# A change to a kernel

A Trainium2 kernel in raw Bass. Each change is traced through the code before it is run; then its result is given, and at the end why.

## The inputs

From the reference program:

~~~python
kernel_name = 'mk_adaln_attn_ffn_d1_seqx_r8_3f3c92'
~~~

The reference program's inputs, by name, type and shape:

~~~text
x: float32 [8, 128, 512]
itok_B_3_7: int32 [8]
itok_B_0_2: int32 [8]
L0_cond_weight: float32 [8, 512, 512]
L0_attn_Wq: float32 [512, 512]
L0_attn_Wk: float32 [512, 128]
L0_attn_Wv: float32 [512, 128]
L0_attn_Wo: float32 [512, 512]
L0_attn_cos: float32 [512, 16]
L0_attn_sin: float32 [512, 16]
L0_cond2_W: float32 [512, 512]
L0_cond2_lora_A: float32 [5, 512, 32]
L0_cond2_lora_B_w: float32 [512, 32]
L0_ffn_W_base: float32 [512, 512]
L0_ffn_b_base: float32 [512]
L0_ffn_W_router: float32 [8, 512]
L0_ffn_A: float32 [8, 16, 512]
L0_ffn_B: float32 [8, 512, 16]
~~~

## The kernel

This version passes the check below. Parts that the changes do not touch are left out, as marked.

~~~python
from contextlib import ExitStack
import concourse.bass as bass
from concourse import mybir
ALU = mybir.AluOpType
ACT = mybir.ActivationFunctionType
AX_X = mybir.AxisListType.X
AX_XY = mybir.AxisListType.XY
F32 = mybir.dt.float32
F32R = mybir.dt.float32r
U32 = mybir.dt.uint32
I32 = mybir.dt.int32
BF16 = mybir.dt.bfloat16
P = 128
MASKED = -3.0e38
def build_program(nc, x, x_t, cond_ids, lora_ids, cond_w_t, w_q, w_kv, w_o, cos, sin, w2, lora_a, lora_b,
                  base_t, base_bias, router_t, experts_a_t, experts_b, out):
    BATCH, T, D = x.shape
    assert T == P
    KT = D // P
    HD = cos.shape[1]
    KV = w_kv.shape[1] // 2
    GROUPS = KV // HD
    PER = D // KV
    HEADS = GROUPS * PER
    PAIRS = GROUPS // 2
    TILE = 2 * HD
    assert KV == P and TILE == 32 and PAIRS == 4 and PER == 4
    EXPERTS = router_t.shape[1]
    RANK = experts_a_t.shape[1] // EXPERTS
    LR = lora_a.shape[2]
    GATES = EXPERTS + EXPERTS * RANK
    NCOND, NLORA = cond_w_t.shape[0], lora_a.shape[0]
    QK = D + KV
    QKV = D + 2 * KV
    FFN = GATES + D
    HALF = FFN // 2
    LEFT = D - HALF
    SCORE_SCALE = float(HD) ** -0.5
    LORA_SCALE = 16 / 32
    MOE_SCALE = 32 / 16
    with ExitStack() as ctx:
        def sb(name, shape, dt=F32):
            return ctx.enter_context(nc.sbuf_tensor(name, shape, dt))
        def sem(name):
            return ctx.enter_context(nc.semaphore(name))
        assert P // LR == 4
        LOW_X, LOW_B, LOW_A = 1, 2, 3
        class Pair:
            def __init__(self, hi, lo):
                self.hi, self.lo = hi, lo
        def pair(name, shape):
            return Pair(sb(name + "_hi", shape, F32R), sb(name + "_lo", shape, F32R))
        bank = [ctx.enter_context(nc.psum_tensor(f"bank{i}", [P, 512], F32)) for i in range(8)]
        s_ps = bank[0:4]
        c_ps, d_ps, x_ps, y_ps = bank[4:8]
        SIDE = slice(D - P, D)
# ... lines 57 to 65 left out
        def part(at, size):
            return shared[:, at:at + KT * size].rearrange("p (k n) -> p k n", k=KT)
# ... lines 68 to 144 left out
        zeroed, tables_made, owns_made, sin_signed = (sem("zeroed"), sem("tables_made"), sem("owns_made"),
                                                      sem("sin_signed"))
# ... lines 147 to 153 left out
        c_done, c_copied, ct_done, ct_hi, ct_lo = (sem("c_done"), sem("c_copied"), sem("ct_done"), sem("ct_hi"),
                                                   sem("ct_lo"))
        q_done, kv_done, rope_q, rope_k, qk_ready, v_ready = (sem("q_done"), sem("kv_done"), sem("rope_q"),
                                                              sem("rope_k"), sem("qk_ready"), sem("v_ready"))
        qkt_done, q_hi, q_lo, k_hi, k_lo = sem("qkt_done"), sem("q_hi"), sem("q_lo"), sem("k_hi"), sem("k_lo")
        scored, maxed, max_split, max_t, max_spread = (sem("scored"), sem("maxed"), sem("max_split"), sem("max_t"),
# ... lines 160 to 171 left out
        FUSED = 2 * (KT + 1)
        ctx_ps = lambda r, e: ((c_ps, s_ps[0]) if r == LAST else (y_ps, c_ps) if r == LAST - 1 else (c_ps, d_ps))[e]
        attn_ps = lambda r: s_ps[1] if r == LAST else y_ps if r == LAST - 1 else x_ps
        max_ps = lambda t: d_ps if t == LAST else c_ps
        left_ps = lambda r: s_ps[2] if r == LAST else c_ps
        base_ps = lambda r: s_ps[0] if r == LAST else c_ps
        right_ps = lambda r: s_ps[3] if r == LAST else x_ps
        fused_cols = (slice(0, HALF), slice(HALF, FFN))
        fused_ps = lambda n: (c_ps if n % 2 and n < 8 else x_ps)[:, 0:HALF]
        four_times = lambda t: t[:, :, :].unsqueeze(2).broadcast_to([P, KT, P // LR, LR])
        f32 = lambda ap: ap.bitcast(F32)
        flat = lambda t: t[:, :, :].rearrange("p a b -> p (a b)")
        ROUNDS = range(1, BATCH - 1)
        LAST = BATCH - 1
        batch = lambda b: 0 <= b < BATCH
# ... lines 187 to 189 left out
        def _(sp):
            def load_condition(g):
                n = sp.value_load(ids[0:1, g:g + 1], min_val=0, max_val=NCOND - 1)
                if g == 1:
                    sp.wait_ge(cond_lo_first, KT)
                else:
                    sp.wait_ge(cond_lo, KT * (g - 1))
                sp.wait_ge(xt_lo, g)
                sp.dma_start(cond_raw[:, :, :],
                             cond_w_t[bass.ds(n, 1), :, :].rearrange("a (k p) o -> p (a k) o", p=P)
                             ).then_inc(cond_in, 16)
                sp.dma_start(xt_raw[:, :, :], x_t[g:g + 1, :, :].rearrange("a (k p) s -> p (a k) s", p=P)
                             ).then_inc(xt_in, 16)
            def load_batch(b):
                n = sp.value_load(ids[0:1, b + BATCH:b + BATCH + 1], min_val=0, max_val=NLORA - 1)
                if b > 0:
                    sp.wait_ge(a_lo, b)
                sp.dma_start(a_raw[:, :, :], lora_a[bass.ds(n, 1), :, :].rearrange("a (k p) r -> p (a k) r", p=P)
                             ).then_inc(a_in, 16)
                if b > 0:
                    sp.wait_ge(x1_ready, b)
                sp.dma_start(x_nat[:, :], x[b:b + 1, :, :].rearrange("a s d -> s (a d)")).then_inc(x_in, 16)
            def store(q):
                sp.wait_ge(out_ready, q + 1)
                sp.dma_start(out[q:q + 1, :, :].rearrange("a s d -> s (a d)"), out_sb[:, :]).then_inc(out_free, 16)
# ... lines 215 to 239 left out
            def later_weights():
                sp.dma_start(bias_row[:, :], base_bias.partition_broadcast(P)).then_inc(bias_in, 16)
                sp.dma_start(stage_c[:, :], experts_b).then_inc(b_in, 16)
                sp.wait_ge(w2_lo, KT)
                sp.dma_start(stage_b[:, :].rearrange("p (k n) -> p k n", k=KT),
                             w_o.rearrange("(k p) n -> p k n", p=P)).then_inc(o_in, 16)
# ... lines 246 to 264 left out
        def _(pool):
# ... lines 266 to 287 left out
            def split_xt(g):
                pool.wait_ge(xt_hi, g + 1)
                pool.tensor_tensor(xt.lo[:, :, :], xt_raw[:, :, :], f32(xt.hi[:, :, :]), ALU.subtract
                                   ).then_inc(xt_lo, 1)
            def split_condition(g, k):
                pool.wait_ge(cond_hi, KT * g + k + 1)
                pool.tensor_tensor(cond_w.lo[:, k, :], cond_raw[:, k, :], f32(cond_w.hi[:, k, :]), ALU.subtract
                                   ).then_inc(cond_lo, 1)
            def split_output():
                for k in range(KT):
                    pool.wait_ge(o_hi, k + 1)
                    pool.tensor_tensor(o_w.lo[:, k, :], stage_b[:, k * D:(k + 1) * D], f32(o_w.hi[:, k, :]),
                                       ALU.subtract).then_inc(o_lo, 1)
            def split_experts():
                pool.wait_ge(b_hi, 1)
                pool.tensor_tensor(moe_b.lo, stage_c[:, :], f32(moe_b.hi), ALU.subtract).then_inc(b_lo, 1)
            def split_a(b):
                pool.wait_ge(a_hi, b + 1)
                pool.tensor_tensor(lora_aw[:, :, LOW_A, :], a_raw[:, :, :], f32(lora_aw[:, :, 0, :]), ALU.subtract
                                   ).then_inc(a_lo, 1)
            def add_rotated(f, multiplied, at, w):
                pool.wait_ge(multiplied, f + 1)
                pool.tensor_tensor(qk[:, at:at + w], rope_a[:, at:at + w], rope_b[:, at:at + w], ALU.add
                                   ).then_inc(qk_ready, 1)
            def add_bias(r):
                if r == 0:
                    pool.wait_ge(bias_in, 16)
                pool.wait_ge(x1_ready, r + 1)
                if r > 0:
                    pool.wait_ge(out_ready, r)
                pool.tensor_tensor(x1_bias[:, :], x1[:, :], bias_row[:, :], ALU.add).then_inc(x1b_ready, 1)
            tables()
            split_xt(0)
            for f in range(2):
                split_condition(f + 1, 0)
                split_condition(f + 1, 1)
                add_rotated(f, rope_k, D, KV)
                add_rotated(f, rope_q, 0, D)
                split_condition(f + 1, 2)
                split_condition(f + 1, 3)
                split_xt(f + 1)
            for t in ROUNDS:
# ... lines 330 to 336 left out
                if batch(f):
                    add_rotated(f, rope_k, D, KV)
                    add_rotated(f, rope_q, 0, D)
                if prep:
# ... lines 341 to 349 left out
        def _(act):
            def copy(out, in_, scale=1.0):
                return nc.scalar.activation(out, in_, ACT.Copy, scale=scale)
            def split_xt(g):
                act.wait_ge(xt_in, 16 * (g + 1))
                copy(flat(xt.hi), flat(xt_raw)).then_inc(xt_hi, 1)
            def split_condition(g, ks):
                for k in ks:
                    if g == 0:
                        act.wait_ge(cond_first_in[k], 16)
                    else:
                        act.wait_ge(cond_in, 16 * g)
                    copy(cond_w.hi[:, k, :], cond_raw[:, k, :]).then_inc(cond_hi, 1)
            def split_qkv(k):
                act.wait_ge(qkv_in[k], 32)
                copy(qkv_w.hi[:, k, :], stage_a[:, k * QKV:(k + 1) * QKV]).then_inc(qkv_hi, 1)
            def split_rank():
                act.wait_ge(lb_in, 16)
                copy(lora_bw.hi[:, :, :, :], four_times(lora_b_raw)).then_inc(lb_hi, 1)
            def split_second(k):
                act.wait_ge(w2_in[k], 16)
                copy(w2_w.hi[:, k, :], stage_b[:, k * D:(k + 1) * D]).then_inc(w2_hi, 1)
            def split_ffn(k):
                act.wait_ge(ffn_in, 32)
                act.wait_ge(base_in[k], 16)
                copy(ffn_w.hi[:, k, :], stage_d[:, k * FFN:(k + 1) * FFN]).then_inc(ffn_hi, 1)
            def split_fused(n):
                act.wait_ge(fused, n + 1)
                to = lora_g[:, fused_cols[n % 2]] if n < 2 else fused_w.hi[:, n // 2 - 1, fused_cols[n % 2]]
                copy(to, fused_ps(n)).then_inc(fused_hi, 1)
            def split_output():
                act.wait_ge(o_in, 16)
                act.wait_ge(fused, FUSED)
                for k in range(KT):
                    copy(o_w.hi[:, k, :], stage_b[:, k * D:(k + 1) * D]).then_inc(o_hi, 1)
                act.wait_ge(b_in, 16)
                copy(moe_b.hi, stage_c[:, :]).then_inc(b_hi, 1)
            def split_a(b):
                act.wait_ge(a_in, 16 * (b + 1))
                if b > 0:
                    act.wait_ge(low_done, b)
                copy(lora_aw[:, :, 0:LOW_A, :], a_raw[:, :, :].unsqueeze(2).broadcast_to([P, KT, LOW_A, LR])
                     ).then_inc(a_hi, 1)
            def exp_top(q):
                act.wait_ge(gating, 6 * q + 4)
                nc.scalar.activation(top_exp[:, :], top_less[:, :], ACT.Exp).then_inc(top_exped, 1)
            def copy_c(f):
                act.wait_ge(c_done, f + 1)
                copy(turn[:, :], y_ps[:, :]).then_inc(c_copied, 1)
            def split_hidden(q):
                act.wait_ge(ht_done, q + 1)
                copy(hidden_t.hi, d_ps[:, SIDE]).then_inc(ht_hi, 1)
            def split_c(f):
                act.wait_ge(ct_done, f + 1)
                copy(flat(c_t.hi), y_ps[:, :]).then_inc(ct_hi, 1)
            def spread_maxima(t):
                if t > 0:
                    act.wait_ge(scored_t, 8 * t)
                act.wait_ge(max_t, t + 1)
                for p in range(PER):
                    last = copy(max_rows[:, p, :], max_ps(t)[:, SIDE], own_p[:, p:p + 1])
                last.then_inc(max_spread, 1)
            def split_context(r):
                act.wait_ge(ctx_normed, r + 1)
                copy(flat(ctx_t.hi), ctx_n[:, :]).then_inc(ctx_hi, 1)
            def copy_v(f):
                act.wait_ge(kv_done, f + 1)
                if f == 0:
                    act.wait_ge(zeroed, 9)
                v = d_ps[:, KV:2 * KV].rearrange("s (j e d) -> s j e d", e=2, d=HD)
                for e in range(2):
                    copy(v_ones[f % 2][e][:, :, 0, :], v[:, :, e, :]).then_inc(v_ready, 1)
            def split_qk(f):
                act.wait_ge(qkt_done, f + 1)
                if f == 0:
                    act.wait_ge(owns_made, 3)
                for e in range(2):
                    copy(k_pad[f % 2].hi[:, e, :], d_ps[:, SIDE], own_e[:, e:e + 1]).then_inc(k_hi, 1)
                copy(flat(q_t[f % 2].hi), y_ps[:, :], SCORE_SCALE).then_inc(q_hi, 1)
            def exp_scores(t, e):
                if t == 0:
                    act.wait_ge((qkv_lo, ffn_lo)[e], KT)
                if t > 0:
                    act.wait_ge(ctx_done, 2 * t - 1 + e)
                for j in range(PAIRS):
                    act.wait_ge(scored_t, 8 * t + PAIRS * e + j + 1)
                    nc.scalar.activation(probs_t[e][j], s_ps[j][:, :], ACT.Exp).then_inc(exped, 1)
            def split_x1(r):
                act.wait_ge(x1t_done, r + 1)
                copy(flat(x1_t.hi), attn_ps(r)[:, :]).then_inc(x1t_hi, 1)
            split_xt(0)
            split_rank()
            split_condition(0, range(KT))
            split_ffn(0)
            split_ffn(1)
            split_ffn(2)
            copy_c(0)
            split_ffn(3)
            split_c(0)
            for k in range(KT):
                split_second(k)
            split_fused(0)
            split_qkv(0)
            split_qkv(1)
            split_fused(1)
            split_qkv(2)
            split_qkv(3)
            split_fused(2)
            split_fused(3)
            split_condition(1, range(2))
            copy_v(0)
            split_condition(1, range(2, KT))
            split_fused(4)
            split_xt(1)
            split_fused(5)
            split_qk(0)
            split_fused(6)
            copy_c(1)
            split_fused(7)
            split_c(1)
            split_condition(2, range(KT))
            split_xt(2)
            copy_v(1)
            spread_maxima(0)
            exp_scores(0, 0)
            split_qk(1)
            split_fused(8)
            exp_scores(0, 1)
            split_fused(9)
            split_a(0)
            split_output()
            for t in ROUNDS:
                f, r, q, g = t + 1, t - 1, t - 2, t + 2
                prep = batch(f) and batch(g)
                if batch(q):
                    exp_top(q)
                if batch(f):
                    copy_c(f)
                if batch(q):
                    split_hidden(q)
                if batch(f):
                    split_c(f)
                if prep:
                    split_condition(g, range(KT))
                    split_xt(g)
                if batch(f):
                    copy_v(f)
                if batch(r):
                    split_context(r)
                if batch(t):
                    spread_maxima(t)
                if batch(t):
                    exp_scores(t, 0)
                if batch(f):
                    split_qk(f)
                if batch(r):
                    split_x1(r)
                if batch(t):
                    exp_scores(t, 1)
                if batch(t):
                    split_a(t)
            exp_top(LAST - 2)
            spread_maxima(LAST)
            split_context(LAST - 1)
            exp_scores(LAST, 0)
            split_hidden(LAST - 2)
            exp_scores(LAST, 1)
            split_x1(LAST - 1)
            split_context(LAST)
            split_a(LAST)
            exp_top(LAST - 1)
            split_hidden(LAST - 1)
            split_x1(LAST)
            exp_top(LAST)
            split_hidden(LAST)
        @block.vector
        def _(dve):
            def low_of(lo, value, hi):
                return nc.vector.tensor_tensor(lo, value, f32(hi), ALU.subtract)
            def owns():
                dve.wait_ge(tables_made, 1)
                nc.vector.tensor_reduce(own_e[:, :], ident[:, :].rearrange("r (j e d) -> r e j d", e=2, d=HD), AX_XY,
                                        ALU.add).then_inc(owns_made, 1)
                nc.vector.tensor_reduce(own_p[:, :], ident[:, :].rearrange("r (a p e) -> r p a e", p=PER, e=2), AX_XY,
                                        ALU.add).then_inc(owns_made, 1)
                nc.vector.tensor_reduce(own_max[:, :],
                                        ident[:, :].rearrange("r (j i e) -> r e j i", i=TILE // 2, e=2)
                                        [:, :, :, 0:2 * PER], AX_XY, ALU.add).then_inc(owns_made, 1)
                dve.wait_ge(owns_made, 3)
                for e in range(2):
                    nc.vector.tensor_copy(pick_max[e][:, :], own_max[:, e:e + 1].broadcast_to([P, P])
                                          ).then_inc(owns_made, 1)
                dve.wait_ge(tables_made, 2 + PAIRS)
                nc.vector.tensor_copy(ident_b[:, :], ident[:, :]).then_inc(owns_made, 1)
                nc.vector.tensor_copy(later_b[:, :, :], later[:, :, :]).then_inc(owns_made, 1)
            def split_condition(k):
                dve.wait_ge(cond_hi, k + 1)
                low_of(cond_w.lo[:, k, :], cond_raw[:, k, :], cond_w.hi[:, k, :]).then_inc(cond_lo_first, 1)
            def split_qkv(k):
                dve.wait_ge(qkv_hi, k + 1)
                low_of(qkv_w.lo[:, k, :], stage_a[:, k * QKV:(k + 1) * QKV], qkv_w.hi[:, k, :]).then_inc(qkv_lo, 1)
            def sign_sin():
                dve.wait_ge(tables_in, 32)
                nc.vector.tensor_scalar(rope_sin[:, 0:HD // 2], rope_sin[:, 0:HD // 2], -1.0, None, ALU.mult
                                        ).then_inc(sin_signed, 1)
            def split_rank():
                dve.wait_ge(lb_hi, 1)
                low_of(lora_bw.lo[:, :, :, :], four_times(lora_b_raw), lora_bw.hi[:, :, :, :]).then_inc(lb_lo, 1)
            def split_second(k):
                dve.wait_ge(w2_hi, k + 1)
                low_of(w2_w.lo[:, k, :], stage_b[:, k * D:(k + 1) * D], w2_w.hi[:, k, :]).then_inc(w2_lo, 1)
            def split_ffn(k):
                dve.wait_ge(ffn_hi, k + 1)
                low_of(ffn_w.lo[:, k, :], stage_d[:, k * FFN:(k + 1) * FFN], ffn_w.hi[:, k, :]).then_inc(ffn_lo, 1)
            def split_fused(n):
                dve.wait_ge(fused_hi, n + 1)
                cols = fused_cols[n % 2]
                if n < 2:
                    rows = slice(LOW_B * LR, (LOW_B + 1) * LR)
                    low_of(lora_g[rows, cols], fused_ps(n)[rows, :], lora_g[rows, cols]).then_inc(fused_lo, 1)
                else:
                    low_of(fused_w.lo[:, n // 2 - 1, cols], fused_ps(n), fused_w.hi[:, n // 2 - 1, cols]
                           ).then_inc(fused_lo, 1)
            def maxima(t, p):
                dve.wait_ge(scored, PER * t + (2 if p < 2 else PER))
                if t > 0 or p > 1:
                    dve.wait_ge(maxed, HEADS * t + 2 * PAIRS * (p - 1))
                nc.vector.memset(waited[0:1, p:p + 1], 0.0)
                for j in range(PAIRS):
                    for e in range(2):
                        at = (p % 2) * 2 * P + e * P
                        nc.vector.tensor_tensor_reduce(thrown[:, p % 2, j, e, :], s_ps[j][:, at:at + P], causal[:, :], -1.0,
                                                       -MASKED, ALU.add, ALU.min,
                                                       neg_max[:, j, 2 * p + e:2 * p + e + 1]).then_inc(maxed, 1)
            def split_maxima(t):
                if t > 0:
                    dve.wait_ge(max_t, t)
                dve.wait_ge(maxed, HEADS * (t + 1))
                nc.vector.tensor_copy(max_cols[:, :, 0, :].bitcast(F32R), neg_max[:, :, :]).then_inc(max_split, 1)
                dve.wait_ge(max_split, 2 * t + 1)
                nc.vector.tensor_tensor(max_cols[:, :, 1, :], neg_max[:, :, :], max_cols[:, :, 0, :], ALU.subtract
                                        ).then_inc(max_split, 1)
            def turn_context(r, e):
                dve.wait_ge(ctx_done, 2 * r + e + 1)
                if r > 0:
                    dve.wait_ge(ctx_scaled, 2 * r - 1 + e)
                nc.vector.transpose(turned[e][:, :, :, :].rearrange("q b s d -> q (b s d)"), ctx_ps(r, e)[:, :]
                                    ).then_inc(ctx_turned, 1)
            def scale_context(r, e):
                dve.wait_ge(ctx_turned, 2 * r + e + 1)
                nc.vector.reciprocal(inv_sum[:, e, :], turned[e][:, :, 1, 0]).then_inc(inverted, 1)
                dve.wait_ge(inverted, 2 * r + e + 1)
                if r > 0:
                    dve.wait_ge(ctx_normed, r)
                nc.vector.tensor_tensor(scaled[:, :, e, :], turned[e][:, :, 0, :],
                                        inv_sum[:, e, :].unsqueeze(2).broadcast_to([P, D // TILE, HD]), ALU.mult
                                        ).then_inc(ctx_scaled, 1)
            def turn_back(r):
                dve.wait_ge(ctx_scaled, 2 * (r + 1))
                if r > 0:
                    dve.wait_ge(ctx_lo, r)
                nc.vector.transpose(ctx_n[:, :], scaled[:, :, :, :].rearrange("q b e d -> q (b e d)")
                                    ).then_inc(ctx_normed, 1)
            def split_context(r):
                dve.wait_ge(ctx_hi, r + 1)
                low_of(flat(ctx_t.lo), ctx_n[:, :], flat(ctx_t.hi)).then_inc(ctx_lo, 1)
            def split_c(f):
                dve.wait_ge(ct_hi, f + 1)
                low_of(flat(c_t.lo), y_ps[:, :], flat(c_t.hi)).then_inc(ct_lo, 1)
            def rotate(f, src, at, n):
                half = HD // 2
                head = lambda tile, at: tile[:, at:at + n * HD].rearrange("s (h d) -> s h d", d=HD)
                tab = lambda tile, lo, w: tile[:, lo:lo + w].unsqueeze(1).broadcast_to([P, n, w])
                nc.vector.tensor_tensor(head(rope_a, at), head(src, 0), tab(rope_cos, 0, HD), ALU.mult)
                for to, frm in ((0, half), (half, 0)):
                    last = nc.vector.tensor_tensor(head(rope_b, at)[:, :, to:to + half],
                                                   head(src, 0)[:, :, frm:frm + half],
                                                   tab(rope_sin, to, half), ALU.mult)
                return last
            def rotate_q(f):
                dve.wait_ge(q_done, f + 1)
                if f == 0:
                    dve.wait_ge(sin_signed, 1)
                else:
                    dve.wait_ge(qkt_done, f)
                rotate(f, y_ps, 0, D // HD).then_inc(rope_q, 1)
            def rotate_k(f):
                dve.wait_ge(v_ready, 2 * (f + 1))
                if f == 0:
                    dve.wait_ge(sin_signed, 1)
                else:
                    dve.wait_ge(qkt_done, f)
                rotate(f, d_ps, D, GROUPS).then_inc(rope_k, 1)
            def split_k(f):
                dve.wait_ge(k_hi, 2 * (f + 1))
                for e in range(2):
                    nc.vector.scalar_tensor_tensor(k_pad[f % 2].lo[:, e, :], d_ps[:, SIDE], own_e[:, e:e + 1],
                                                   f32(k_pad[f % 2].hi[:, e, :]), ALU.mult, ALU.subtract
                                                   ).then_inc(k_lo, 1)
            def split_q(f):
                dve.wait_ge(q_hi, f + 1)
                nc.vector.scalar_tensor_tensor(flat(q_t[f % 2].lo), y_ps[:, :], SCORE_SCALE,
                                               f32(flat(q_t[f % 2].hi)), ALU.mult, ALU.subtract).then_inc(q_lo, 1)
            def add_x(r):
                dve.wait_ge(attn_done, r + 1)
                dve.wait_ge(x_in, 16 * (r + 1))
                if r > 0:
                    dve.wait_ge(x1b_ready, r)
                nc.vector.tensor_tensor(x1[:, :], attn_ps(r)[:, :], x_nat[:, :], ALU.add).then_inc(x1_ready, 1)
            def split_x1(r):
                dve.wait_ge(x1t_hi, r + 1)
                low_of(flat(x1_t.lo), attn_ps(r)[:, :], flat(x1_t.hi)).then_inc(x1t_lo, 1)
            def split_low(r):
                rows = slice(LOW_X * LR, (LOW_X + 1) * LR)
                dve.wait_ge(low_done, r + 1)
                nc.vector.tensor_scalar(low_t, d_ps[:, 0:P], LORA_SCALE, None, ALU.mult).then_inc(low_hi, 1)
                dve.wait_ge(low_hi, r + 1)
                nc.vector.scalar_tensor_tensor(low_rest[rows, :], d_ps[rows, 0:P], LORA_SCALE, f32(low_t[rows, :]),
                                               ALU.mult, ALU.subtract).then_inc(low_rested, 1)
                dve.wait_ge(low_rested, r + 1)
                nc.vector.scalar_tensor_tensor(low_t[rows, :], d_ps[rows, P:2 * P], LORA_SCALE, low_rest[rows, :],
                                               ALU.mult, ALU.add).then_inc(low_lo, 1)
            def choose_experts(q):
                n = 6 * q
                dve.wait_ge(gates_done, q + 1)
                nc.vector.tensor_copy(gates[:, :], left_ps(q)[:, 0:GATES]).then_inc(gating, 1)
                dve.wait_ge(gating, n + 1)
                nc.vector.tensor_reduce(neg_top[:, :], gates[:, 0:EXPERTS], AX_X, ALU.max, negate=True
                                        ).then_inc(gating, 1)
                nc.vector.max(top[:, :], gates[:, 0:EXPERTS]).then_inc(gating, 1)
                dve.wait_ge(gating, n + 3)
                nc.vector.tensor_scalar(top_less[:, :], top[:, 0:2], neg_top[:, 0:1], None, ALU.add
                                        ).then_inc(gating, 1)
                nc.vector.max_index(top_at[:, :], top[:, :], gates[:, 0:EXPERTS]).then_inc(gating, 1)
                dve.wait_ge(gating, n + 5)
                nc.vector.tensor_copy(top_no[:, :], top_at[:, 0:2]).then_inc(gating, 1)
            def add_x_base(q):
                dve.wait_ge(x1b_ready, q + 1)
                nc.vector.tensor_tensor(x1_bias[:, 0:LEFT], base_ps(q)[:, GATES:HALF], x1_bias[:, 0:LEFT], ALU.add
                                        ).then_inc(x_base_added, 1)
            def gate_hidden(q):
                n = 6 * q
                dve.wait_ge(top_exped, q + 1)
                nc.vector.tensor_reduce(top_sum[:, :], top_exp[:, :], AX_X, ALU.add).then_inc(hidden_ready, 1)
                dve.wait_ge(hidden_ready, n + 1)
                nc.vector.reciprocal(top_inv[:, :], top_sum[:, :]).then_inc(hidden_ready, 1)
                dve.wait_ge(hidden_ready, n + 2)
                nc.vector.tensor_scalar(top_w[:, :], top_exp[:, :], top_inv[:, 0:1], MOE_SCALE, ALU.mult, ALU.mult
                                        ).then_inc(hidden_ready, 1)
                dve.wait_ge(hidden_ready, n + 3)
                dve.wait_ge(gating, n + 6)
                for i in range(2):
                    last = nc.vector.tensor_scalar(pick[:, i, :], expert_no[:, :], top_no[:, i:i + 1],
                                                   top_w[:, i:i + 1], ALU.is_equal, ALU.mult)
# ... lines 704 to 711 left out
            def split_hidden(q):
                dve.wait_ge(ht_hi, q + 1)
                low_of(hidden_t.lo, d_ps[:, SIDE], hidden_t.hi).then_inc(ht_lo, 1)
            def add_out(q):
                dve.wait_ge(ffn_done, q + 1)
                dve.wait_ge(x_base_added, q + 1)
                dve.wait_ge(out_free, 16 * (q + 1))
                nc.vector.tensor_tensor(out_sb[:, LEFT:], right_ps(q)[:, 0:HALF], x1_bias[:, LEFT:], ALU.add)
                nc.vector.tensor_tensor(out_sb[:, 0:LEFT], right_ps(q)[:, HALF:D], x1_bias[:, 0:LEFT], ALU.add
                                        ).then_inc(out_ready, 1)
# ... lines 722 to 847 left out
        def _(pe):
            def with_high(out, lhs, rhs, cols):
                for k in range(KT):
                    nc.tensor.matmul(out, lhs.hi[:, k, :], rhs.hi[:, k, cols], start=(k == 0), stop=False)
                    nc.tensor.matmul(out, lhs.hi[:, k, :], rhs.lo[:, k, cols], start=False, stop=False)
            def with_low(out, lhs, rhs, cols, last=True):
                for k in range(KT):
                    mm = nc.tensor.matmul(out, lhs.lo[:, k, :], rhs.hi[:, k, cols], start=False,
                                          stop=(last and k == KT - 1))
                return mm
            def transposes(out, tile):
                for k in range(KT):
                    mm = nc.tensor.transpose(out[:, k * P:(k + 1) * P], tile[:, k * P:(k + 1) * P], ident[:, :])
                return mm
# ... lines 862 to 876 left out
            def transpose_maxima(t):
                pe.wait_ge(max_split, 2 * (t + 1))
                if t == 0:
                    pe.wait_ge(fused_lo, 8)
                if 0 < t < LAST:
                    pe.wait_ge(ctx_turned, 2 * t - 1)
                nc.tensor.transpose(max_ps(t)[:, SIDE], max_cols[:, :, :, :].rearrange("t j i h -> t (j i h)"), ident[:, :]
                                    ).then_inc(max_t, 1)
            def score_t(t, e):
                mask_t(t, e)
                passes_t(t, e)
                less_maxima(t, e)
            def mask_t(t, e):
                if e == 0:
                    pe.wait_ge(maxed, HEADS * (t + 1))
                    if t == 0:
                        pe.wait_ge(owns_made, 7)
                for j in range(PAIRS):
                    if e == 1:
                        pe.wait_ge(exped, 8 * t + j + 1)
                    for b in range(PAIRS):
                        nc.tensor.matmul(s_ps[j][tile_rows(b), :], ident_b[tile_rows(j), tile_rows(j)],
                                         later_b[tile_rows(j), b, :].unsqueeze(1).broadcast_to([TILE, PER, P]),
                                         start=True, stop=False)
            def passes_t(t, e):
                for key, query in passes(k_pad[t % 2], q_t[t % 2]):
                    for j in range(PAIRS):
                        nc.tensor.matmul(s_ps[j][:, :], key[tile_rows(j), e, :], query[tile_rows(j), :, :],
                                         start=False, stop=False)
            def less_maxima(t, e):
                if e == 0:
                    pe.wait_ge(max_spread, t + 1)
                for j in range(PAIRS):
                    nc.tensor.matmul(s_ps[j][:, :], pick_max[e][tile_rows(j), :], max_rows[tile_rows(j), :, :],
                                     start=False, stop=True).then_inc(scored_t, 1)
            def context(r, e):
                if e == 0:
                    pe.wait_ge(v_ready, 2 * (r + 1))
                    if r == LAST:
                        pe.wait_ge(ctx_turned, 2 * r)
                    elif r == LAST - 1:
                        pe.wait_ge(q_lo, BATCH)
                    elif r > 0:
                        pe.wait_ge(x_base_added, r)
                elif r == LAST - 1:
                    pe.wait_ge(x_base_added, r)
                elif 0 < r < LAST:
                    pe.wait_ge(ht_lo, r)
                    pe.wait_ge(low_lo, r)
                for j in range(PAIRS):
                    pe.wait_ge(exped, 8 * r + PAIRS * e + j + 1)
                    mm = nc.tensor.matmul(ctx_ps(r, e)[tile_rows(j), :], v_ones[r % 2][e][:, j, :, :], probs_t[e][j],
                                          start=True, stop=True)
                mm.then_inc(ctx_done, 1)
            def condition(f):
                pe.wait_ge(xt_hi, f + 1)
                pe.wait_ge(xt_lo, f + 1)
                if f > 0:
                    pe.wait_ge(q_lo, f)
                for k in range(KT):
                    if f == 0:
                        pe.wait_ge(cond_lo_first, k + 1)
                    else:
                        pe.wait_ge(cond_lo, KT * (f - 1) + k + 1)
                    nc.tensor.matmul(y_ps[:, :], xt.hi[:, k, :], cond_w.hi[:, k, :], start=(k == 0), stop=False)
                    nc.tensor.matmul(y_ps[:, :], xt.hi[:, k, :], cond_w.lo[:, k, :], start=False, stop=False)
                    mm = nc.tensor.matmul(y_ps[:, :], xt.lo[:, k, :], cond_w.hi[:, k, :], start=False,
                                          stop=(k == KT - 1))
                mm.then_inc(c_done, 1)
            def transpose_c(f):
                pe.wait_ge(c_copied, f + 1)
                if f == 0:
                    pe.wait_ge(tables_made, 1)
                transposes(y_ps, turn).then_inc(ct_done, 1)
            def project_q(f):
                pe.wait_ge(ct_lo, f + 1)
                if f == 0:
                    pe.wait_ge(qkv_lo, KT)
                with_high(y_ps[:, :], c_t, qkv_w, slice(0, D))
                with_low(y_ps[:, :], c_t, qkv_w, slice(0, D)).then_inc(q_done, 1)
            def project_kv(f):
                if f > 1:
                    pe.wait_ge(ctx_turned, 2 * (f - 1))
                with_high(d_ps[:, 0:2 * KV], c_t, qkv_w, slice(D, QKV))
                with_low(d_ps[:, 0:2 * KV], c_t, qkv_w, slice(D, QKV)).then_inc(kv_done, 1)
            def transpose_qk(f):
                pe.wait_ge(qk_ready, 2 * (f + 1))
                nc.tensor.transpose(d_ps[:, SIDE], qk[:, D:QK], ident[:, :])
                transposes(y_ps, qk).then_inc(qkt_done, 1)
            def project_out(r):
                project_out_high(r)
                project_out_low(r)
            def project_out_high(r):
                pe.wait_ge(o_lo, KT)
                pe.wait_ge(ctx_hi, r + 1)
                if r == LAST:
                    pe.wait_ge(exped, 8 * BATCH)
                elif r == LAST - 1:
                    pe.wait_ge(ctx_turned, 2 * r + 1)
                elif r > 0:
                    pe.wait_ge(out_ready, r)
                with_high(attn_ps(r)[:, :], ctx_t, o_w, slice(0, D))
            def project_out_low(r):
                pe.wait_ge(ctx_lo, r + 1)
                with_low(attn_ps(r)[:, :], ctx_t, o_w, slice(0, D)).then_inc(attn_done, 1)
            def transpose_x1(r):
                pe.wait_ge(x1_ready, r + 1)
                transposes(attn_ps(r), x1).then_inc(x1t_done, 1)
            def project_low(r):
                f = r + 2
                if batch(f):
                    pe.wait_ge(k_lo, 2 * (f + 1))
                if r >= LAST - 1:
                    pe.wait_ge(ht_lo, r)
                pe.wait_ge(x1t_hi, r + 1)
                pe.wait_ge(x1t_lo, r + 1)
                pe.wait_ge(a_lo, r + 1)
                for k in range(KT):
                    mm = nc.tensor.matmul(d_ps[:, 0:2 * P], lora_aw[:, k, :, :].rearrange("p a r -> p (a r)"),
                                          x1_both[:, k, :, :], start=(k == 0), stop=(k == KT - 1))
                mm.then_inc(low_done, 1)
            def ffn_high(r, n, to, part=slice(0, HALF)):
                if r == 0:
                    pe.wait_ge(fused_lo, FUSED)
                if n == 1 and r == LAST - 1:
                    pe.wait_ge(out_ready, r)
                if n == 0 and r == LAST - 1:
                    pe.wait_ge(ctx_turned, 2 * r + 3)
                pe.wait_ge(x1t_hi, r + 1)
                with_high(to[:, part], x1_t, fused_w, slice(n * HALF + part.start, n * HALF + part.stop))
            def ffn_low(r, n, to, part=slice(0, HALF)):
                ffn_low_half(r, n, to, part)
                return ffn_rank(r, n, to, part)
            def ffn_low_half(r, n, to, part=slice(0, HALF)):
                cols = slice(n * HALF + part.start, n * HALF + part.stop)
                pe.wait_ge(x1t_lo, r + 1)
                with_low(to[:, part], x1_t, fused_w, cols, last=False)
            def ffn_rank(r, n, to, part=slice(0, HALF)):
                cols = slice(n * HALF + part.start, n * HALF + part.stop)
                pe.wait_ge(low_lo, r + 1)
                return nc.tensor.matmul(to[:, part], low_t, lora_g[:, cols], start=False, stop=(n == 0))
            def project_ffn(r, n, to, part=slice(0, HALF)):
                ffn_high(r, n, to, part)
                return ffn_low(r, n, to, part)
            def transpose_hidden(q):
                pe.wait_ge(hidden_ready, 6 * (q + 1))
                if q == LAST - 2:
                    pe.wait_ge(max_spread, BATCH)
                nc.tensor.transpose(d_ps[:, SIDE], hidden[:, :], ident[:, :]).then_inc(ht_done, 1)
            def finish_ffn(q):
                pe.wait_ge(b_lo, 1)
                pe.wait_ge(ht_hi, q + 1)
                for to, cols, first in ((right_ps(q)[:, 0:HALF], slice(LEFT, D), False),
                                        (right_ps(q)[:, HALF:D], slice(0, LEFT), True)):
                    nc.tensor.matmul(to, hidden_t.hi, moe_b.hi[:, cols], start=first, stop=False)
                    nc.tensor.matmul(to, hidden_t.hi, moe_b.lo[:, cols], start=False, stop=False)
                    if not first:
                        pe.wait_ge(ht_lo, q + 1)
                    mm = nc.tensor.matmul(to, hidden_t.lo, moe_b.hi[:, cols], start=False, stop=True)
                mm.then_inc(ffn_done, 1)
            def fuse(n):
# ... lines 1038 to 1041 left out
                if n >= 2:
                    pe.wait_ge(fused_lo, n - 1 if n < FUSED - 1 else n)
                cols = fused_cols[n % 2]
                for k in range(KT):
                    if n == 0:
                        pe.wait_ge(ffn_lo, k + 1)
                    if n < 2:
                        hi, lo = (w[:, k, :, :].rearrange("p a r -> p (a r)") for w in (lora_bw.hi, lora_bw.lo))
                    else:
                        rows = slice((n // 2 - 1) * P, n // 2 * P)
                        hi, lo = w2_w.hi[:, k, rows], w2_w.lo[:, k, rows]
                    nc.tensor.matmul(fused_ps(n), hi, ffn_w.hi[:, k, cols], start=(k == 0), stop=False)
                    nc.tensor.matmul(fused_ps(n), hi, ffn_w.lo[:, k, cols], start=False, stop=False)
                    mm = nc.tensor.matmul(fused_ps(n), lo, ffn_w.hi[:, k, cols], start=False, stop=(k == KT - 1))
                mm.then_inc(fused, 1)
            def keep_busy(n):
                for _ in range(n):
                    nc.tensor.matmul(d_ps[:, 0:D - P], ident_b[:, :], later_b[:, 0:PAIRS - 1, :], start=True, stop=True)
            condition(0)
            transpose_c(0)
            fuse(0)
            fuse(1)
            fuse(2)
            fuse(3)
            project_q(0)
            project_kv(0)
            fuse(4)
            fuse(5)
            transpose_qk(0)
            fuse(6)
            score(0, 0)
            score(0, 1)
            condition(1)
            fuse(7)
            transpose_c(1)
            score(0, 2)
            score(0, 3)
            project_q(1)
            project_kv(1)
            transpose_maxima(0)
            score_t(0, 0)
            fuse(8)
            transpose_qk(1)
            score_t(0, 1)
            fuse(9)
            score(1, 0)
            score(1, 1)
            for t in ROUNDS:
                f, r, q = t + 1, t - 1, t - 2
                if batch(f):
                    condition(f)
                if batch(r):
                    if t == 1:
                        pe.wait_ge(fused_lo, FUSED)
                    context(r, 0)
                if batch(q):
                    transpose_hidden(q)
                if batch(f):
                    transpose_c(f)
                if batch(t):
                    score(t, 2)
                    score(t, 3)
                if batch(q):
                    finish_ffn(q)
                if batch(r):
                    context(r, 1)
                if batch(f):
                    project_q(f)
                if batch(f):
                    project_kv(f)
                if batch(t):
                    transpose_maxima(t)
                    mask_t(t, 0)
                    passes_t(t, 0)
                if batch(r):
                    project_out_high(r)
                if batch(t):
                    less_maxima(t, 0)
                if batch(r):
                    project_out_low(r)
                if batch(f):
                    transpose_qk(f)
                if batch(t):
                    mask_t(t, 1)
                if batch(r):
                    transpose_x1(r)
                if batch(t):
                    passes_t(t, 1)
                    less_maxima(t, 1)
                if batch(r):
                    ffn_high(r, 0, left_ps(r))
                    ffn_low_half(r, 0, left_ps(r))
                    project_low(r)
                if batch(f):
                    score(f, 0)
                    score(f, 1)
                if batch(r):
                    ffn_rank(r, 0, left_ps(r)).then_inc(gates_done, 1)
                if batch(r) and f < LAST:
                    project_ffn(r, 1, right_ps(r))
            context(LAST - 1, 0)
            context(LAST - 1, 1)
            keep_busy(6)
            score(LAST, 2)
            score(LAST, 3)
            project_ffn(LAST - 2, 1, right_ps(LAST - 2))
            keep_busy(12)
            transpose_maxima(LAST)
            score_t(LAST, 0)
            project_out(LAST - 1)
            transpose_hidden(LAST - 2)
            score_t(LAST, 1)
            context(LAST, 0)
            transpose_x1(LAST - 1)
            finish_ffn(LAST - 2)
            context(LAST, 1)
            keep_busy(5)
            project_low(LAST - 1)
            project_ffn(LAST - 1, 0, left_ps(LAST - 1)).then_inc(gates_done, 1)
            project_ffn(LAST - 1, 1, right_ps(LAST - 1))
            project_out(LAST)
            transpose_hidden(LAST - 1)
            transpose_x1(LAST)
            finish_ffn(LAST - 1)
            keep_busy(6)
            project_low(LAST)
            project_ffn(LAST, 0, left_ps(LAST), slice(0, GATES)).then_inc(gates_done, 1)
            project_ffn(LAST, 0, base_ps(LAST), slice(GATES, HALF)).then_inc(base_done, 1)
            project_ffn(LAST, 1, right_ps(LAST))
            transpose_hidden(LAST)
            finish_ffn(LAST)
def kernel(x, itok_B_3_7, itok_B_0_2, L0_cond_weight, L0_attn_Wq, L0_attn_Wk, L0_attn_Wv, L0_attn_Wo, L0_attn_cos,
           L0_attn_sin, L0_cond2_W, L0_cond2_lora_A, L0_cond2_lora_B_w, L0_ffn_W_base, L0_ffn_b_base,
           L0_ffn_W_router, L0_ffn_A, L0_ffn_B):
    import numpy as np
    import concourse.bacc as bacc
    from concourse.bass_utils import run_bass_kernel_spmd
    lay = np.ascontiguousarray
    a = {k: np.asarray(v) for k, v in locals().items() if k[0] in "xiL"}
    D = a["x"].shape[2]
    HD = a["L0_attn_cos"].shape[1]
    KV = a["L0_attn_Wk"].shape[1]
    GROUPS, PER = KV // HD, D // KV
    experts, _, rank = a["L0_ffn_B"].shape
    arrays = {
        "x": lay(a["x"]),
# ... lines 1188 to 1206 left out
    aps = {n: nc.dram_tensor(n, v.shape, mybir.dt.from_np(v.dtype), kind="ExternalInput").ap()
           for n, v in arrays.items()}
    out = nc.dram_tensor("out", a["x"].shape, F32, kind="ExternalOutput").ap()
# ... lines 1210 to 1213 left out
~~~

## The check

Each version is built for the chip and then run in the instruction-level simulator with its race detector on. The run must end, and the outputs must be finite and agree with the reference within bounds. A version can fail by a data race, a semaphore race, a deadlock, NaN or inf, wrong values, a read of memory that it has not written, or a refusal by the build. The simulator fills memory that was never written with NaN and refuses most reads of bytes that still belong to an earlier tile.

## Change 1, to the kernel above

~~~diff
--- before.py
+++ after.py
@@ -492,12 +492,12 @@
                 if prep:
                     split_condition(g, range(KT))
                     split_xt(g)
+                if batch(t):
+                    spread_maxima(t)
                 if batch(f):
                     copy_v(f)
                 if batch(r):
                     split_context(r)
-                if batch(t):
-                    spread_maxima(t)
                 if batch(t):
                     exp_scores(t, 0)
                 if batch(f):
@@ -634,7 +634,7 @@
                     dve.wait_ge(qkt_done, f)
                 rotate(f, y_ps, 0, D // HD).then_inc(rope_q, 1)
             def rotate_k(f):
-                dve.wait_ge(v_ready, 2 * (f + 1))
+                dve.wait_ge(kv_done, f + 1)
                 if f == 0:
                     dve.wait_ge(sin_signed, 1)
                 else:
@@ -955,12 +955,17 @@
                 with_high(y_ps[:, :], c_t, qkv_w, slice(0, D))
                 with_low(y_ps[:, :], c_t, qkv_w, slice(0, D)).then_inc(q_done, 1)
             def project_kv(f):
+                project_kv_high(f)
+                project_kv_low(f)
+            def project_kv_high(f):
                 if f > 1:
                     pe.wait_ge(ctx_turned, 2 * (f - 1))
                 with_high(d_ps[:, 0:2 * KV], c_t, qkv_w, slice(D, QKV))
+            def project_kv_low(f):
                 with_low(d_ps[:, 0:2 * KV], c_t, qkv_w, slice(D, QKV)).then_inc(kv_done, 1)
             def transpose_qk(f):
                 pe.wait_ge(qk_ready, 2 * (f + 1))
+                pe.wait_ge(v_ready, 2 * (f + 1))
                 nc.tensor.transpose(d_ps[:, SIDE], qk[:, D:QK], ident[:, :])
                 transposes(y_ps, qk).then_inc(qkt_done, 1)
             def project_out(r):
@@ -1108,17 +1113,15 @@
                 if batch(f):
                     project_q(f)
                 if batch(f):
-                    project_kv(f)
+                    project_kv_high(f)
                 if batch(t):
                     transpose_maxima(t)
-                    mask_t(t, 0)
-                    passes_t(t, 0)
-                if batch(r):
-                    project_out_high(r)
-                if batch(t):
-                    less_maxima(t, 0)
-                if batch(r):
-                    project_out_low(r)
+                if batch(f):
+                    project_kv_low(f)
+                if batch(t):
+                    score_t(t, 0)
+                if batch(r):
+                    project_out(r)
                 if batch(f):
                     transpose_qk(f)
                 if batch(t):
~~~

### Trace

1. The diff, hunk by hunk:
   - ACT rounds: `spread_maxima(t)` moves ahead of `copy_v(f)` and `split_context(r)`. It touches `max_ps(t)`, `max_rows`, `max_t`, `max_spread`.
   - DVE `rotate_k`: the wait `v_ready >= 2*(f+1)` becomes `kv_done >= f+1`. It touches `d_ps` (bank 5), `rope_a`, `rope_b`.
   - PE `project_kv`: split into `project_kv_high` and `project_kv_low`. The prologue still calls both together.
   - PE `transpose_qk`: gains `pe.wait_ge(v_ready, 2 * (f + 1))`.
   - PE rounds: the order becomes kv high, `transpose_maxima(t)`, kv low, `score_t(t, 0)`, `project_out(r)`.

2. Hunk one, ACT order. For t=1, `spread_maxima(1)` waits `scored_t >= 8` and `max_t >= 2`. All of `scored_t` for t=0 comes from the prologue. `max_t` reaches 2 from `transpose_maxima(1)`, which PE now issues before the end of the kv group. Does that transpose need anything ACT now issues after the spread? Its printed waits are `max_split >= 4` and `ctx_turned >= 1`. PE work in front of it waits on `ct_lo` (from `split_c`), `ht_hi` and `exped` of the round before, all earlier in ACT's order. `copy_v(2)` and `split_context(0)` are not among them. ACT and PE alone form no cycle.

3. Does the earlier spread overwrite `max_rows` that is still being read? The readers are `less_maxima(t-1, e)`, which bring `scored_t` to 8t, and the spread still waits for `8 * t`. Its source for t < LAST is `c_ps`. The DVE read of `c_ps` by `turn_context(r, 0)` must finish first: `ctx_turned >= 2t-1 = 2r+1` covers it. The next PE write to `c_ps` is `ffn_high(r, 0, c_ps)`, after `less_maxima(t, 0)` has waited `max_spread >= t+1`. That place is ordered.

4. The split kv group. High opens `d_ps[:, 0:256]` with start=True at k=0. `transpose_maxima(t)` in ROUNDS has t at most LAST-1, so it writes `c_ps[:, 384:512]`, bank 4. By the Trainium skill's PSUM page, a first matmul clears written bits only in its own 2 KiB bank, so bank 5's open sum survives. `project_kv_low` then adds with start=False and closes. `kv_done` still rises once, on the last matmul. For f=2 the wait `ctx_turned >= 2` frees `d_ps` of `ctx_ps(0, 1)` first, and for f=3 it is 4. The sum is intact.

5. Could kv low behind `transpose_maxima(t)` deadlock with DVE? The transpose needs `split_maxima(t)`, and `kv_done` now comes after it. A DVE order with `rotate_k(t+1)` ahead of `split_maxima(t)` would close a cycle. The DVE round sequence is among the lines left out, so nothing printed decides this.

6. `score_t(t, 0)` then `project_out(r)`. `mask_t(t, 0)` waits `maxed >= 16*(t+1)`; `passes_t` uses `k_pad[t%2]`, `q_t[t%2]`, as before; `less_maxima` waits `max_spread`. `project_out` waits on `o_lo`, `ctx_hi`, `out_ready >= r` and `ctx_lo`; nothing in the score path needs its result. On ACT, `split_x1(r)` still precedes `exp_scores(t, 1)`, and PE still issues `transpose_x1(r)` before `passes_t(t, 1)`. No printed line closes a cycle. Banks are s_ps 0 to 3 and x_ps, disjoint.

7. `transpose_qk(f)` writes `d_ps[:, 384:512]`, bank 5. `copy_v(f)` on ACT reads bank 5. Formerly the order came through `qk_ready`, since `rotate_k` waited on `v_ready`. With that wait gone the new `v_ready >= 2*(f+1)` supplies it: `copy_v` increments twice per f, so 2, 4, 6 match f=0, 1, 2. PE against ACT is closed here, and PE against DVE by `qk_ready`, which follows `rope_k`.

8. The remaining pair is DVE against ACT. `copy_v(f)` runs after `act.wait_ge(kv_done, f + 1)` and reads `v = d_ps[:, KV:2 * KV]`, columns 128 to 255 of bank 5, all 128 partitions, in two activations. `rotate_k(f)` now runs after `dve.wait_ge(kv_done, f + 1)` and calls `rotate(f, d_ps, D, GROUPS)`. With GROUPS=8 and HD=16 it reads `head(src, 0)`, columns 0 to 127 of the same bank on all 128 partitions, in three `tensor_tensor` instructions. Is there any other order between them?

9. At f=0, `kv_done` rising to 1 releases both. ACT additionally waits `zeroed >= 9`; DVE additionally waits `sin_signed >= 1`. Neither is set by the other's read. At f=1 DVE also waits `qkt_done >= 1`, long satisfied. At f=2 (t=1) ACT has the spread in front, with `max_t >= 2`, which PE raises before `kv_done` reaches 3; DVE's `qkt_done >= 2` comes from the prologue. At f=LAST the picture is the same. No wait makes `rotate_k(f)` follow `copy_v(f)` or the reverse: `v_ready` now gates PE only, and `rope_k` goes to the pool engine.

10. Does it matter that both only read, at disjoint columns? The Trainium skill's PSUM page says any two of the engines on one bank and quadrant at once raise `PSUM_COLLISION`, reads against reads included and disjoint columns included, with wrong data for the readers. Its rule is to guard by bank and quadrant, not by address. The old `v_ready` wait did exactly that. Other bank-sharing pairs printed are serial, such as `split_k` behind `k_hi`, `split_q` behind `q_hi`, `split_x1` behind `x1t_hi`, `split_fused` behind `fused_hi`.

11. Other effects of the earlier rotation: `rope_a[:, D:]` and `rope_b[:, D:]` are rewritten only after `qkt_done >= f`, so the pool's add for f-1 has ended. `v_ones[f % 2]` is rewritten after `kv_done`, which PE raises after `context(f-2, 1)`; matmuls complete in order. Both hold.

12. Weighing: the operands, counts and accumulation are sound. The DVE order leaves a deadlock possible but not visible. The visible fault is the unordered pair on bank 5, `copy_v(f)` against `rotate_k(f)`, released by the same `kv_done` from f=0 on, before any round is reached. The forecast is a PSUM bank conflict reported as a data race.

Verdict before the run: it fails with a data race (chance of passing: 17 in 100).

### Result

The version failed with a data race.

~~~text
PsumBankConflict: PSUM bank conflict (core 0): DVE READ(bank5) and the earlier Activation READ(bank5) both use PSUM bank 5, partitions 0-31, and nothing orders them: the earlier instruction is Activation instruction #27 and engine DVE is only synchronized with Activation instructions through #24.
Prior Instruction I-630 : ACT Activation wait:S[zeroed]>=9 out=[dt.float32@v_ones00_set:[[128, 128], [32, 4], [1, 16]]] in=[dt.float32@bank5_set+128:[[512, 128], [32, 4], [1, 16]], 0, 1, 0] func=ActivationFunctionType.Copy  update:S[v_ready]++1
Current Instruction I-1138 : DVE TensorTensor wait:S[sin_signed]>=1 out=[dt.float32@rope_a_set+512:[[640, 128], [1, 128]]] in=[dt.float32@bank5_set:[[512, 128], [1, 128]], dt.float32@rope_cos_set:[[16, 128], [0, 8], [1, 16]]] op=AluOpType.mult 
~~~

## Trying a fix

Steps 8 to 10 found this. In the message, Activation I-630 is the first `copy_v(0)` read at `bank5_set+128`, waiting `zeroed>=9`; DVE I-1138 is the first multiply of `rotate_k(0)`, waiting `sin_signed>=1`. The `rotate_k` wait must again be on `v_ready`.

~~~diff
--- before.py
+++ after.py
@@ -635,5 +635,5 @@
                 rotate(f, y_ps, 0, D // HD).then_inc(rope_q, 1)
             def rotate_k(f):
-                dve.wait_ge(kv_done, f + 1)
+                dve.wait_ge(v_ready, 2 * (f + 1))
                 if f == 0:
                     dve.wait_ge(sin_signed, 1)
~~~

Both activations of `copy_v(f)` increment `v_ready`, so `2 * (f + 1)` puts each DVE read of bank 5 behind them, and behind `kv_done` through ACT. The split projection, the earlier spread and the PE wait stay. The risk is a deadlock hidden so far: `copy_v(f)` now follows `spread_maxima(t)`, so a left-out DVE order with `rotate_k(f)` ahead of `split_maxima(t)` would close a cycle. A pass is more likely than not. Chance of passing: 70 in 100.

The patched version passed the check.

The pass bears out that the unordered pair was the fault, and no deadlock showed. The DVE round order is among the lines left out, so the printed code alone does not show that the patch is free of one. The patch cures the fault; the patched version was not run on a chip. It gives up the change's earlier `rotate_k`. The added `v_ready` wait in `transpose_qk` is now redundant, since `qk_ready` follows `rope_k`. No run tested the other hunks one by one.

## Why change 1 failed

The deciding rule is on the Trainium skill's PSUM page: two engines that read one bank and quadrant at once collide, even at disjoint columns. Before the change, `v_ready >= 2*(f+1)` held the rotation behind both copies. The page measured error 1004 and mostly wrong data for colliding readers, so the same is to be expected on a chip when the two reads overlap in time. This kernel on a chip: not run.

The trace in hindsight. The forecast was right, and by the true cause. Steps 8 to 10 decided it.

Step 6 is false in one number: "`mask_t(t, 0)` waits `maxed >= 16*(t+1)`". The code waits `HEADS * (t + 1)`; GROUPS is 128/16 = 8 and PER is 4, so HEADS is 32 and the wait is 32*(t+1). The finding does not rest on it.

Step 5 left a deadlock open because the DVE round order is left out. The patched version keeps `transpose_maxima(t)` ahead of `project_kv_low(f)` and ran to its end, so no deadlock showed there. The failing run stopped earlier and settles nothing about it.

To carry over. When a wait between two engines that read or write one PSUM bank and quadrant is removed or moved to a third engine, check that the two still have an order between themselves. Reads at disjoint columns of one bank and quadrant need it too.
